# A change to a kernel

A Trainium2 kernel in raw Bass. Each change is traced through the code before it is run; then its result is given, and at the end why.

## The inputs

From the reference program:

~~~python
kernel_name = 'mk_xattn_ffn_d4_seqx_r8_6f2d93'
~~~

The reference program's inputs, by name, type and shape:

~~~text
x: float32 [1, 1024, 128]
ctx_1024: float32 [1, 6404, 128]
mask_BxSxS2_bf1: bool [1, 1024, 6404]
L0_xattn_Wq: float32 [128, 128]
L0_xattn_bq: float32 [128]
L0_xattn_Wk: float32 [128, 128]
L0_xattn_bk: float32 [128]
L0_xattn_Wv: float32 [128, 128]
L0_xattn_bv: float32 [128]
L0_xattn_Wo: float32 [128, 128]
L0_xattn_bo: float32 [128]
L0_ffn_w_gate: float32 [128, 8]
L0_ffn_c_fc: float32 [8, 128, 384]
L0_ffn_c_proj: float32 [8, 192, 128]
L1_xattn_W_q: float32 [128, 128]
L1_xattn_b_q: float32 [128]
L1_xattn_W_k: float32 [128, 128]
L1_xattn_b_k: float32 [128]
L1_xattn_W_v: float32 [128, 128]
L1_xattn_b_v: float32 [128]
L1_xattn_W_out: float32 [128, 128]
L1_xattn_b_out: float32 [128]
L1_ffn_norm_w: float32 [128]
L1_ffn_router_w: float32 [128, 8]
L1_ffn_w1: float32 [8, 128, 256]
L1_ffn_w3: float32 [8, 128, 256]
L1_ffn_w2: float32 [8, 256, 128]
L2_xattn_Wq: float32 [128, 128]
L2_xattn_Wk: float32 [128, 128]
L2_xattn_Wv: float32 [128, 128]
L2_xattn_Wo: float32 [128, 128]
L2_ffn_router_w: float32 [128, 8]
L2_ffn_router_b: float32 [8]
L2_ffn_expert_up: float32 [8, 512, 128]
L2_ffn_expert_down: float32 [8, 128, 512]
L3_xattn_W_q: float32 [128, 128]
L3_xattn_b_q: float32 [128]
L3_xattn_W_k: float32 [128, 128]
L3_xattn_b_k: float32 [128]
L3_xattn_W_v: float32 [128, 128]
L3_xattn_b_v: float32 [128]
L3_xattn_W_o: float32 [128, 128]
L3_xattn_b_o: float32 [128]
L3_ffn_Wr: float32 [8, 128]
L3_ffn_br: float32 [8]
L3_ffn_Wl1: float32 [8, 128, 512]
L3_ffn_bl1: float32 [8, 512]
L3_ffn_Wl2: float32 [8, 256, 128]
L3_ffn_bl2: float32 [8, 128]
L3_ffn_biases_N: float32 [8]
~~~

## The kernel

This version passes the check below. Parts that the changes do not touch are left out, as marked.

~~~python
from contextlib import ExitStack
import concourse.bass as bass
from concourse import mybir
ALU = mybir.AluOpType
ACT = mybir.ActivationFunctionType
AX = mybir.AxisListType
F32 = mybir.dt.float32
F16 = mybir.dt.float16
U32 = mybir.dt.uint32
U16 = mybir.dt.uint16
U8 = mybir.dt.uint8
I32 = mybir.dt.int32
P = 128
D = 128
T = 1024
NT = T // P
KEYS = 6404
HEADS, DH = 16, 8
HG = 4
NG = HEADS // HG
ROWS = P // HG
QB = 512
NQB = T // QB
QT = QB // P
KT = -(-KEYS // P)
CH = 512
NCH = -(-KEYS // CH)
VC = DH + 1
M_ROW = 3 * DH
M_SCALE = 64.0
SCALE = float(DH) ** -0.5
E = 8
EU = 4
CAPACITY = 512
MASKED = 32768.0
M_LEAST = -16384.0
FOLD = 4
PIECES = 16
CTX_PIECES = [(0, 2), (2, 6), (6, 10), (10, NCH)]
RING = 4
SIDE = 3
EARLY = 2
V_EARLY, MASK_EARLY = 5, 4
V_NORM, V_LOGITS = 6, 2
LAG = 1
FFN = [dict(fs=96, nk=2, gated=True, act=ACT.Silu, loops=1, alpha=1.0, beta=0.0),
       dict(fs=128, nk=2, gated=True, act=ACT.Silu, loops=2, alpha=1e-9, beta=1.0),
       dict(fs=128, nk=4, gated=False, act=ACT.Gelu, loops=1, alpha=1.0, beta=0.0),
       dict(fs=128, nk=2, gated=True, act=ACT.Silu, loops=1, alpha=0.0, beta=1.0)]
def keys_of(kt):
    return min(P, KEYS - kt * P)
def chunk_of(c):
    return min(CH, KEYS - c * CH)
class Count:
    def __init__(self, handle):
        self.handle, self.n = handle, 0
    def by(self, instruction, step=1):
        instruction.then_inc(self.handle, step)
        self.n += step
        return self.n
def build(nc, A, out):
    ctx = ExitStack()
    with ctx:
        def sb(name, shape, dt=F32):
            return ctx.enter_context(nc.sbuf_tensor(name, shape, dt))
        pe, act, dve, pool, sp = nc.tensor, nc.scalar, nc.vector, nc.gpsimd, nc.sync
        S = ctx.enter_context(nc.psum_tensor("scores", [P, 4, CH], F32))
        MX = ctx.enter_context(nc.psum_tensor("side", [P, SIDE, CH], F32))
        AV = ctx.enter_context(nc.psum_tensor("av", [P, CH], F32))
        MISC = MX[:, 2, :]
        ctxT = sb("ctxT", [P, KEYS])
        xs = sb("xs", [P, NT, D])
        xn = sb("xn", [P, NT, D])
        xnT = sb("xnT", [P, T])
        sq = sb("sq", [P, NT, D])
        stat = sb("stat", [P, 4, NT])
        KA = sb("KA", [P, KEYS], F16)
        KB = sb("KB", [P, KEYS], F16)
        V_all = sb("V_all", [P, KT, HEADS, VC])
        Vst = sb("Vst", [P, KT, HG, VC])
        Qst = sb("Qst", [P, NG, T], F16)
        QPa = sb("QPa", [P, HG, QB], F16)
        QPb = sb("QPb", [P, HG, QB], F16)
        prob = sb("prob", [P, RING, 2 * QB])
        kb32 = sb("kb32", [P, 2, CH])
        hi16 = sb("hi16", [P, 2, CH], F16)
        mpart = sb("mpart", [P, QT, HG, NCH])
        folds = prob[:].rearrange("p r c -> p (r c)").bitcast(F16).rearrange("p (u j c) -> p u j c", u=2, j=FOLD)
        mm = sb("mm", [P, QT, HG])
        Mx = sb("Mx", [P, QT, HG, ROWS])
        oS = sb("oS", [P, QB])
        rden = sb("rden", [P, QT, HG])
        o_tok = sb("o_tok", [P, NT, D])
        cst = sb("cst", [P, 3])
        ident = sb("ident", [P, P])
        upper = sb("upper", [P, P])
        ones = sb("ones", [P, P])
        iota = sb("iota", [P, E])
        aw = [dict(q=sb(f"Wq{i}", [P, NG, P]), k=sb(f"Wk{i}", [P, P]), v=sb(f"Wv{i}", [P, P]),
                   o=sb(f"Wo{i}", [P, P]), b=sb(f"bq{i}", [P, NG]), bk=sb(f"bk{i}", [P, 1]), r=sb(f"bvo{i}", [P, 2, P]))
# ... lines 101 to 103 left out
        kparts = nc.dram_tensor("kparts", [2, 2, P, KEYS], F16, kind="Internal").ap()
# ... lines 105 to 137 left out
        r1 = sb("r1", [P, 3, NT])
        names = ["seq", "score", "exp", "av", "mxs", "mxr", "qproj", "qsplit", "qstack", "kproj", "kcopy", "ksplit", "kput0", "kput1", "kget", "qready", "ostore",
                 "vstage", "avout", "otr", "dvs", "mtr", "proj", "evac", "stack", "h", "hact", "hready",
                 "y", "yread", "cur", "cwcur", "mload0", "mload1", "mload2", "mload3", "mconv0", "mconv1", "msum",
                 "pair", "copied", "folded"]
        handles = [ctx.enter_context(nc.semaphore("s_" + n)) for n in names]
        sem = {n: Count(h) for n, h in zip(names, handles)}
        cleared = range(min(h.num for h in handles), max(h.num for h in handles) + 1)
        assert len(cleared) == len(handles)
        d_const = Count(ctx.enter_context(nc.semaphore("d_const")))
        d_ctx = [Count(ctx.enter_context(nc.semaphore(f"d_ctx{i}"))) for i in range(len(CTX_PIECES))]
        d_stack = [Count(ctx.enter_context(nc.semaphore(f"d_stack{i}"))) for i in range(4)]
        d_attn = [Count(ctx.enter_context(nc.semaphore(f"d_attn{i}"))) for i in range(4)]
        d_ffn = [Count(ctx.enter_context(nc.semaphore(f"d_ffn{i}"))) for i in range(4)]
        d_out = Count(ctx.enter_context(nc.semaphore("d_out")))
        mask_n, mask_read = [0, 0], {}
        side = {"n": 0, "bank": 0, "read": {}}
        def side_bank(only=None):
            side["bank"] = b = side["n"] % SIDE if only is None else only
            side["n"] += 1
            wait(pe, *side["read"].get(b, ("seq", 0)))
            return MX[:, b, :]
        def side_read(name):
            side["read"][side["bank"]] = (name, sem[name].n)
        def barrier():
            nc.all_engine_barrier(sems_to_clear=cleared)
            for c in sem.values():
                c.n = 0
            mask_n[:] = [0, 0]
            mask_read.clear()
            side.update(n=0, read={})
        def wait(eng, name, value=None):
            value = sem[name].n if value is None else value
            if value > 0:
                eng.wait_ge(sem[name].handle, value)
        def after(eng):
            wait(eng, "seq")
            return eng
        def step(instruction):
            sem["seq"].by(instruction)
        def load_attn(l):
            w = aw[l % 2]
            for dst, src in ((w["q"], A[f"Wq{l}"]), (w["k"], A[f"Wk{l}"]), (w["v"], A[f"Wv{l}"]),
                             (w["o"], A[f"Wo{l}"]), (w["b"], A[f"bq{l}"]), (w["bk"], A[f"bk{l}"])):
                d_attn[l].by(sp.dma_start(dst[:], src), 16)
            d_attn[l].by(sp.dma_start(w["r"][:], A[f"bvo{l}"].partition_broadcast(P)), 16)
        def load_ffn(l):
            f = FFN[l]
            nin = f["fs"] * f["nk"] * (2 if f["gated"] else 1)
            d_ffn[l].by(sp.dma_start(Fin[:, :, 0:nin], A[f"Fin{l}"]), 16)
            d_ffn[l].by(sp.dma_start(Fout[0:f["fs"], :, 0:f["nk"], :], A[f"Fout{l}"]), 16)
# ... lines 189 to 196 left out
        def loaded(eng, c):
            eng.wait_ge(c.handle, c.n)
        for dst, src in ((xs, A["x"].rearrange("(t p) d -> p t d", p=P)), (cst, A["cst"]),
                         (ident, A["ident"]), (upper, A["upper"]), (ones, A["ones"])):
            d_const.by(sp.dma_start(dst[:], src), 16)
        d_const.by(sp.dma_start(iota[:], A["iota"].partition_broadcast(P)), 16)
        load_attn(0)
# ... lines 204 to 207 left out
        for buf in (QPa, QPb):
            pool.memset(buf[:].rearrange("p h q -> p (h q)").bitcast(F32), 0.0)
        pool.memset(V_all[:, :, :, DH:VC], 1.0)
        dve.memset(Mx[:], 0.0)
        dve.memset(KA[:].bitcast(F32), 0.0)
        barrier()
        def broadcast(ap, shape):
            return ap.broadcast_to(shape)
        def norm(dst, src, eps, centre=True, weight=None):
            full = [P, NT, D]
            cur = src
            if centre:
                step(after(dve).tensor_reduce(stat[:, 0, :], src[:], AX.X, ALU.add))
                step(after(dve).tensor_scalar(stat[:, 1, :], stat[:, 0, :], 1.0 / D, None, ALU.mult))
                step(after(dve).tensor_tensor(dst[:], src[:], broadcast(stat[:, 1, :].unsqueeze(2), full), ALU.subtract))
                cur = dst
            step(after(dve).tensor_tensor(sq[:], cur[:], cur[:], ALU.mult))
            step(after(dve).tensor_reduce(stat[:, 2, :], sq[:], AX.X, ALU.add))
            step(after(dve).tensor_scalar(stat[:, 1, :], stat[:, 2, :], 1.0 / D, eps, ALU.mult, ALU.add))
            step(after(act).activation(stat[:, 2, :], stat[:, 1, :], ACT.Sqrt))
            step(after(dve).reciprocal(stat[:, 3, :], stat[:, 2, :]))
            step(after(dve).tensor_tensor(dst[:], cur[:], broadcast(stat[:, 3, :].unsqueeze(2), full), ALU.mult))
            if weight is not None:
                step(after(dve).tensor_tensor(dst[:], dst[:], broadcast(weight[:].unsqueeze(1), full), ALU.mult))
        def transpose_tiles(dst, tile_of):
            for b in range(NQB):
                after(pe)
                for t in range(QT):
                    last = pe.transpose(S[:, b, t * P:(t + 1) * P], tile_of(b * QT + t), ident[:])
                step(last)
            step(after(act).activation(dst[:, 0:CH], S[:, 0, :], ACT.Copy))
            step(after(dve).tensor_copy(dst[:, CH:T], S[:, 1, :]))
        def stack_q(l, i):
            g, qb = i // NQB, i % NQB
            cols = slice(qb * QB, (qb + 1) * QB)
            psum = side_bank()
            sem["qproj"].by(pe.matmul(psum, aw[l % 2]["q"][:, g, :], xnT[:, cols], start=True, stop=True))
            wait(act, "qproj")
            wait(act, "qstack", i - 1)
            act.activation(hi16[:, i % 2, :], psum, ACT.Identity, bias=bq[:, 1, g:g + 1], scale=gamma)
            sem["qsplit"].by(act.activation(kb32[:, i % 2, :], psum, ACT.Identity, bias=bq[:, 0, g:g + 1], scale=beta))
            side_read("qsplit")
            wait(dve, "qsplit")
            sem["qstack"].by(dve.tensor_tensor(Qst[:, g, cols], kb32[:, i % 2, :], hi16[:, i % 2, :], ALU.add))
        def project_k(l, c, sub, only):
            w = chunk_of(c)
            cols = slice(c * CH, c * CH + w)
            slot, used = c % 2, 32 * (c // 2)
            bias = aw[l % 2]["bk"][:]
            bank = side_bank(only)[:, 0:w]
            sem["kproj"].by(pe.matmul(bank, aw[l % 2]["k"][:], ctxT[:, cols], start=True, stop=True))
            wait(act, "kproj")
            wait(act, f"kput{slot}", used)
            wait(act, "ksplit", c - 1)
            act.activation(hi16[:, slot, 0:w], bank, ACT.Identity, bias=bias)
            sem["kcopy"].by(act.activation(kb32[:, slot, 0:w], bank, ACT.Identity, bias=bias))
            side_read("kcopy")
            wait(sub, "kcopy")
            wait(sub, f"kput{slot}", used)
            sem["ksplit"].by(sub.tensor_tensor(lo16[:, slot, 0:w], kb32[:, slot, 0:w], hi16[:, slot, 0:w], ALU.subtract))
            wait(sp, "kcopy")
            wait(sp, "ksplit")
            for part, buf in enumerate((hi16, lo16)):
                sem[f"kput{slot}"].by(sp.dma_start(kparts[l % 2, part, :, cols], buf[:, slot, 0:w]), 16)
        def project_first_k():
            parts = (KB[:], prob[:].rearrange("p r c -> p (r c)").bitcast(F16)[:, 0:KEYS])
            bias = aw[0]["bk"][:]
            for d, (a, b) in zip(d_ctx, CTX_PIECES):
                loaded(pe, d)
                for c in range(a, b):
                    w = chunk_of(c)
                    cols = slice(c * CH, c * CH + w)
                    bank = side_bank()[:, 0:w]
                    sem["kproj"].by(pe.matmul(bank, aw[0]["k"][:], ctxT[:, cols], start=True, stop=True))
                    wait(act, "kproj")
                    wait(act, "ksplit", c - 1)
                    act.activation(parts[0][:, cols], bank, ACT.Identity, bias=bias)
                    sem["kcopy"].by(act.activation(kb32[:, c % 2, 0:w], bank, ACT.Identity, bias=bias))
                    side_read("kcopy")
                    wait(dve, "kcopy")
                    sem["ksplit"].by(dve.tensor_tensor(parts[1][:, cols], kb32[:, c % 2, 0:w], parts[0][:, cols],
                                                       ALU.subtract))
                wait(sp, "kcopy")
                wait(sp, "ksplit")
                cols = slice(a * CH, min(b * CH, KEYS))
                for part in range(2):
                    sem["kput0"].by(sp.dma_start(kparts[0, part, :, cols], parts[part][:, cols]), 16)
            put_k()
        def put_k():
            wait(sp, "kput0")
            wait(sp, "kput1")
        def get_stack(dst, l, g, count):
            for h in range(HG):
                for block, part in enumerate((0, 0, 1)):
                    row = ROWS * h + DH * block
                    count.by(sp.dma_start(dst[row:row + DH, :], kparts[l % 2, part, bass.ds(g * HG * DH + h * DH, DH), :]), 16)
        def mask_tile(kind, src, n, w):
            i = mask_n[kind]
            mask_n[kind] += 1
            slot = i % 2
            load, conv = f"mload{2 * kind + slot}", f"mconv{kind}"
            wait(sp, conv, i - 1)
            sem[load].by(sp.dma_start(m8[0:n, kind, slot, 0:w], src), 16)
            wait(pool, load)
            wait(pool, *mask_read.get((kind, slot), ("seq", 0)))
            sem[conv].by(pool.tensor_scalar(m16[0:n, kind, slot, 0:w], m8[0:n, kind, slot, 0:w], 1.0, MASKED,
                                            ALU.subtract, ALU.mult))
            wait(pe, conv)
            return m16[0:n, kind, slot, 0:w]
        def read_by(kind, name):
            mask_read[kind, (mask_n[kind] - 1) % 2] = (name, sem[name].n)
        ITEMS = [(qt, c, h) for qt in range(QT) for c in range(NCH) for h in range(HG)]
        def max_product(i, K, QPn, qb, masked, tile):
            qt, c, h = ITEMS[i]
            w = chunk_of(c)
            if masked and h == 0:
                first = (qb * QT + qt) * P
                tile[0] = mask_tile(1, A["mask"][first:first + P, c * CH:c * CH + w], P, w)
            bank = side_bank()[:, 0:w]
            ins = pe.matmul(bank, QPn[:, h, qt * P:(qt + 1) * P], K[:, c * CH:c * CH + w],
                            start=True, stop=not masked)
            if masked:
                ins = pe.matmul(bank, bigI[:], tile[0], start=False, stop=True)
            sem["mxs"].by(ins)
            if masked:
                read_by(1, "mxs")
            wait(dve, "mxs")
            sem["mxr"].by(dve.tensor_reduce(mpart[:, qt, h, c:c + 1], bank, AX.X, ALU.max))
            side_read("mxr")
        def phase(l, probs, ready_q, K, QP, nxt, kprep, pending, store_o, ring, qb, masked):
            softmax = l != 2
            pairs, only = (2, None) if softmax and nxt is not None else (3, SIDE - 1)
            first_score = sem["exp"].n
            items = []
            if nxt is not None and softmax:
                items = ITEMS
            mtile = [None]
            done = 0
            group_done = {}
            def max_item(i):
                if i == 0:
                    wait(pe, "qready", nxt[3])
                    wait(pe, "kget", nxt[2])
                max_product(i, nxt[0], nxt[1], 1 - qb, masked, mtile)
            mask16 = {}
            def scores(kt, half):
                n = keys_of(kt)
                if masked and half == 0:
                    mask16["tile"] = mask_tile(0, A["maskT"][kt * P:kt * P + n, qb * QB:(qb + 1) * QB], n, QB)
                r = ring["n"]
                ring["n"] += 1
                wait(pe, "exp", r - pairs + 1 if r >= first_score + pairs else first_score)
                if pairs == 3 and r % pairs == 2:
                    for b in range(2):
                        wait(pe, *side["read"].pop(b, ("seq", 0)))
                pair = S[:, 2 * (r % pairs):2 * (r % pairs) + 2, :] if r % pairs < 2 else MX[:, 0:2, :]
                if kt == 0 and half == 0:
                    wait(pe, "qready", ready_q)
                for i in range(2):
                    bank = pair[0:n, i, :]
                    ins = pe.matmul(bank, K[:, kt * P:kt * P + n], QP[:, 2 * half + i, :], start=True, stop=not masked)
                    if masked:
                        ins = pe.matmul(bank, bigI[0:n, 0:n], mask16["tile"], start=False, stop=True)
                sem["score"].by(ins)
                if masked:
                    read_by(0, "score")
                wait(act, "score")
                wait(act, "av", ring["owner"][r % RING])
                sem["exp"].by(act.activation(
                    probs[0:n, r % RING, :], pair[0:n].rearrange("p a b -> p (a b)"),
                    ACT.Exp if softmax else ACT.Sigmoid, scale=SCALE))
                group_done[2 * kt + half] = (sem["exp"].n, r)
            def attend(kt):
                n = keys_of(kt)
                wait(pe, "exp", group_done[2 * kt + 1][0])
                if kt == 0:
                    wait(pe, "avout")
                    wait(pe, "vstage")
                for h in range(HG):
                    slot = group_done[2 * kt + h // 2][1] % RING
                    ins = pe.matmul(AV[ROWS * h:ROWS * h + VC, :], Vst[0:n, kt, h, :],
                                    probs[0:n, slot, (h % 2) * QB:(h % 2) * QB + QB],
                                    start=kt == 0, stop=kt == KT - 1)
                sem["av"].by(ins)
                for half in range(2):
                    ring["owner"][group_done[2 * kt + half][1] % RING] = sem["av"].n
            def maxima(upto):
                nonlocal done
                while done < len(items) and done * (KT - EARLY) * 4 < len(items) * upto:
                    max_item(done)
                    done += 1
            for kt in range(KT + LAG):
                if kt < KT:
                    scores(kt, 0)
                    maxima(4 * kt + 2)
                    scores(kt, 1)
                    maxima(4 * kt + 3)
                    if kt == LAG - 1:
                        for p in pending:
                            p()
                        pending.clear()
                if kt >= LAG:
                    attend(kt - LAG)
                if kt < KT:
                    maxima(4 * kt + 4)
                if kprep and kt >= 3 and (kt - 3) % 3 == 0 and (kt - 3) // 3 < NCH:
                    project_k(l + 1, (kt - 3) // 3, pool, only)
                if kt == KT - EARLY and items:
                    finish_max(nxt[1], masked)
            def output():
                wait(act, "av", av_end)
                wait(act, "otr")
                sem["avout"].by(act.activation(oS[:], AV[:], ACT.Copy))
                wait(pe, "avout")
                bank = side_bank(only)
                for qt in range(QT):
                    ins = pe.transpose(bank[:, qt * P:(qt + 1) * P], oS[:, qt * P:(qt + 1) * P], ident[:])
                sem["otr"].by(ins)
                wait(dve, "otr")
                o = bank.rearrange("p (q h c) -> p q h c", q=QT, h=HG)
                dst = store_o()
                if softmax:
                    wait(dve, "ostore")
                    if masked:
                        sem["dvs"].by(dve.tensor_scalar(rden[:], o[:, :, :, DH], 1e-30, None, ALU.max))
                        wait(dve, "dvs")
                        sem["dvs"].by(dve.reciprocal(rden[:], rden[:]))
                    else:
                        sem["dvs"].by(dve.reciprocal(rden[:], o[:, :, :, DH]))
                    wait(dve, "dvs")
                    sem["ostore"].by(dve.tensor_tensor(dst, o[:, :, :, 0:DH],
                                                         broadcast(rden[:].unsqueeze(3), [P, QT, HG, DH]), ALU.mult))
                else:
                    sem["ostore"].by(dve.tensor_copy(dst, o[:, :, :, 0:DH]))
                side_read("ostore")
            av_end = sem["av"].n
            pending.append(output)
        def finish_max(QPn, masked):
            wait(dve, "mxr")
            sem["dvs"].by(dve.tensor_reduce(mm[:], mpart[:], AX.X, ALU.max))
            wait(dve, "dvs")
            wait(dve, "mtr")
            if masked:
                sem["dvs"].by(dve.tensor_scalar(mm[:], mm[:], M_LEAST * M_SCALE, None, ALU.max))
                wait(dve, "dvs")
            sem["dvs"].by(dve.tensor_scalar(Mx[:, :, :, M_ROW], mm[:], -1.0 / M_SCALE, None, ALU.mult))
            wait(pe, "dvs")
            bank = side_bank()
            for qt in range(QT):
                ins = pe.transpose(bank[:, qt * P:(qt + 1) * P], Mx[:, qt, :, :].rearrange("p h r -> p (h r)"), ident[:])
            sem["mtr"].by(ins)
            wait(dve, "mtr")
            wait(dve, "mxs")
            for h in range(HG):
                rows = slice(ROWS * h, ROWS * h + ROWS)
                sem["qready"].by(dve.tensor_tensor(QPn[rows, h, :], QPn[rows, h, :], bank[rows, :], ALU.add))
            side_read("qready")
        def fill(QPn, g, qb):
            flat = Qst[:].rearrange("p g t -> p (g t)")
            for h in range(HG):
                rows = slice(ROWS * h, ROWS * h + ROWS)
                sem["qready"].by(dve.tensor_copy(QPn[rows, h, :], flat[rows, bass.ds(g * T + qb * QB, QB)]))
        def stage_v(g):
            src = V_all[:].rearrange("p k h c -> p k (h c)")
            dst = Vst[:].rearrange("p k h c -> p k (h c)")
            w = HG * VC
            full = KT - 1
            pool.tensor_copy(dst[:, 0:full, :], src[:, 0:full, bass.ds(g * w, w)])
            n = keys_of(full)
            sem["vstage"].by(pool.tensor_copy(dst[0:n, full, :], src[0:n, full, bass.ds(g * w, w)]))
        def group(l, g, last, masked=False):
            ring = {"n": 0, "owner": [0] * RING}
            pending = []
            stage_v(g)
            if last and l < 3:
                for eng in (pe, act):
                    loaded(eng, d_attn[l + 1])
            if not last:
                get_stack(KB, l, g + 1, sem["kget"])
            fill(QPb, g, 1)
            q1 = sem["qready"].n
            def store(qb):
                def at():
                    return o_tok[:, qb * QT:(qb + 1) * QT, bass.ds(g * ROWS, ROWS)].rearrange("p q (h c) -> p q h c", h=HG)
                return at
            phase(l, prob, 0, KA, QPa, (KA, QPb, 0, q1), last and l < 3, pending, store(0), ring, 0, masked)
            ready = sem["qready"].n
            nxt = None
            if not last:
                wait(dve, "score")
                fill(QPa, g + 1, 0)
                nxt = (KB, QPa, sem["kget"].n, sem["qready"].n)
            phase(l, prob, ready, KA, QPb, nxt, False, pending, store(1), ring, 1, masked)
            for p in pending:
                p()
            if not last:
                wait(dve, "score")
                wait(dve, "kget")
                step(dve.tensor_copy(KA[:], KB[:]))
            elif l < 3:
                put_k()
            barrier()
        VJ = -(-KT // 4)
        def project_v(l, j, only=None):
            bank = side_bank(only)
            tiles = range(4 * j, min(4 * j + 4, KT))
            for kt in tiles:
                n = keys_of(kt)
                ins = pe.matmul(bank[0:n, (kt % 4) * P:(kt % 4 + 1) * P], ctxT[:, kt * P:kt * P + n],
                                aw[l % 2]["v"][:], start=True, stop=True)
            sem["proj"].by(ins)
            wait(act, "proj")
            for part in ([t for t in tiles if keys_of(t) == P], [t for t in tiles if keys_of(t) < P]):
                if part:
                    a, k, n = part[0], len(part), keys_of(part[0])
                    src = bank[0:n, (a % 4) * P:(a % 4 + k) * P].rearrange("p (k h c) -> p k h c", k=k, h=HEADS)
                    sem["evac"].by(act.activation(V_all[0:n, a:a + k, :, 0:DH], src, ACT.Copy))
            side_read("evac")
        def first_max(masked):
            tile = [None]
            wait(pe, "qready")
            for i in range(len(ITEMS)):
                max_product(i, KA, QPa, 0, masked, tile)
            finish_max(QPa, masked)
        def open_layer(l, extra):
            wait(pe, "qready")
            steps = []
            def fold(step_, *operands):
                wait(dve, "folded")
                sem["folded"].by(step_(*operands))
            def folds_of(u, qt, h, copied):
                buf = folds[:, u % 2]
                def halves(x, width):
                    return lambda: fold(dve.tensor_tensor, x[:, 0:width], x[:, 0:width], x[:, width:2 * width], ALU.max)
                flat = buf.rearrange("p j c -> p (j c)")
                w = FOLD * CH
                def first():
                    wait(dve, "copied", copied)
                    halves(flat, w)()
                todo = [first]
                while w > CH // 2:
                    w //= 2
                    todo.append(halves(flat, w))
                todo.append(lambda: fold(dve.tensor_reduce, mpart[:, qt, h, 0:2 * FOLD],
                                         flat[:, 0:w].rearrange("p (a b) -> p a b", a=2 * FOLD), AX.X, ALU.max))
                return todo
            folded = []
            for u, (qt, h) in enumerate((qt, h) for qt in range(QT) for h in range(HG)):
                if l == 0 and V_EARLY <= u + V_EARLY < VJ:
                    project_v(l, u + V_EARLY)
                if 0 < u < NG * NQB:
                    stack_q(l, u)
                for x in extra[u]:
                    x()
                for j in range(FOLD):
# ... lines 563 to 565 left out
                    for i in range(2):
                        c = 2 * j + i
                        ins = pe.matmul(pair[:, i, :], QPa[:, h, qt * P:(qt + 1) * P], KA[:, c * CH:(c + 1) * CH],
                                        start=True, stop=True)
                    sem["pair"].by(ins)
                    wait(act, "pair")
                    if u >= 2 and j == 0:
                        wait(act, "folded", folded[u - 2])
                    sem["copied"].by(act.activation(folds[:, u % 2, j, :], pair.rearrange("p a b -> p (a b)"), ACT.Copy,
                                                    scale=1.0 / M_SCALE))
                    if steps:
                        steps.pop(0)()
                    max_product((qt * NCH + 2 * FOLD + j) * HG + h, KA, QPa, 0, False, None)
                for c in range(3 * FOLD, NCH):
# ... lines 580 to 582 left out
                if u:
                    folded.append(sem["folded"].n)
                steps = folds_of(u, qt, h, sem["copied"].n)
            for x in steps:
# ... lines 587 to 591 left out
        def groups(l, masked):
            with nc.Fori(0, NG - 1) as g:
                group(l, g, False, masked)
            group(l, NG - 1, True, masked)
        MASK_N = KEYS * T // P // 2 // PIECES
        assert MASK_N * 2 * PIECES * P == KEYS * T and 257 * MASK_N < 1 << 24
        def sum_mask(i):
            flat = A["mask"].rearrange("(p r) k -> p (r k)", p=P)
            both = Vst[:].rearrange("p k h c -> p (k h c)").bitcast(U16)
            first = (i % 2) * (MASK_N + MASK_N % 2)
            buf = both[:, first:first + MASK_N]
            wait(sp, "msum", i - 1)
            sem[f"mload{i % 2}"].by(sp.dma_start(buf.bitcast(U8), flat[:, 2 * i * MASK_N:2 * (i + 1) * MASK_N]), 16)
            wait(act, f"mload{i % 2}")
            sem["msum"].by(act.activation(buf, buf, ACT.Copy, accum_out=msum[:, i:i + 1]))
        def count_mask():
            wait(dve, "msum")
            sem["dvs"].by(dve.tensor_reduce(mflag[:, 0:1], msum[:], AX.X, ALU.min))
            wait(dve, "dvs")
            sem["dvs"].by(dve.tensor_scalar(mflag[:, 1:2], mflag[:, 0:1], 257.0 * MASK_N, None, ALU.is_ge))
            wait(pe, "dvs")
            bank = side_bank()
            sem["msum"].by(pe.matmul(bank[:, 0:1], ones[:], mflag[:, 1:2], start=True, stop=True))
            wait(dve, "msum")
            sem["ostore"].by(dve.tensor_copy(mcount[:], bank[:, 0:1]))
            side_read("ostore")
        def masked_groups():
            step(after(dve).tensor_scalar(bigI[:], ident[:], MASKED, None, ALU.mult))
            fill(QPa, 0, 0)
            for t in range(NT):
# ... lines 622 to 624 left out
                wait(dve, "mload0")
                sem["msum"].by(dve.tensor_reduce(rowany[:, t:t + 1], u8, AX.X, ALU.max))
            barrier()
            first_max(True)
            barrier()
            groups(0, True)
            for kt in range(KT):
                n = keys_of(kt)
                last = pe.matmul(MISC[:, 0:HEADS * VC], ones[0:n, :], V_all[0:n, kt, :, :].rearrange("p h c -> p (h c)"),
                                 start=kt == 0, stop=kt == KT - 1)
            step(last)
            mean = MISC[:, 0:HEADS * VC].rearrange("p (h c) -> p h c", h=HEADS)[:, :, 0:DH]
            step(after(dve).tensor_scalar(vmean[:].rearrange("p (h c) -> p h c", h=HEADS), mean, 1.0 / KEYS, None, ALU.mult))
# ... lines 638 to 642 left out
        def attention(l):
            w = aw[l % 2]
            norm(xn, xs, 1e-5)
            transpose_tiles(xnT, lambda t: xn[:, t, :])
            for eng in (pe, act, dve, pool):
                loaded(eng, d_attn[l])
            for j, factor in enumerate((beta, gamma)):
# ... lines 650 to 662 left out
            if l == 0:
                for j in range(V_EARLY):
                    project_v(0, j)
                for i in range(MASK_EARLY):
                    sum_mask(i)
            for eng in (pe, dve):
                loaded(eng, d_stack[l])
            for t in range(QT):
                last = pe.matmul(AV[:, t * P:(t + 1) * P], zeros[:], zeros[:], start=True, stop=True)
            sem["proj"].by(last)
            wait(dve, "qstack")
            fill(QPa, 0, 0)
            if l != 2:
                open_layer(l, [[lambda i=i: sum_mask(i)] if l == 0 and i >= MASK_EARLY else [] for i in range(PIECES)])
            else:
                for i in range(1, NG * NQB):
                    stack_q(l, i)
# ... lines 680 to 682 left out
            if l == 0:
# ... lines 684 to 686 left out
                with nc.Else():
                    masked_groups()
            else:
                groups(l, False)
            if l != 2:
                step(after(dve).tensor_tensor(o_tok[:], o_tok[:], broadcast(w["r"][:, 0, :].unsqueeze(1), [P, NT, D]), ALU.add))
            transpose_tiles(xnT, lambda t: o_tok[:, t, :])
            for b in range(NQB):
                after(pe)
                for t in range(QT):
                    tt = b * QT + t
                    last = pe.matmul(MX[:, b, t * P:(t + 1) * P], xnT[:, tt * P:(tt + 1) * P], w["o"][:],
                                     start=True, stop=True)
                step(last)
            for b in range(NQB):
                src = MX[:, b, :].rearrange("p (t d) -> p t d", d=D)
                part = xs[:, b * QT:(b + 1) * QT, :]
                step(after(dve).tensor_tensor(part, part, src, ALU.add))
            step(after(dve).tensor_tensor(xs[:], xs[:], broadcast(w["r"][:, 1, :].unsqueeze(1), [P, NT, D]), ALU.add))
            barrier()
        def route(l, beside):
            f = FFN[l]
            full = [P, NT, E]
            L = MISC[:, 0:NT * E].rearrange("p (t e) -> p t e", e=E)
            after(pe)
            for t in range(NT):
                last = pe.matmul(L[:, t, :], xnT[:, t * P:(t + 1) * P], Wg[:], start=True, stop=True)
            step(last)
            logits = sem["seq"].n
            for x in beside[:V_LOGITS]:
                x()
            wait(dve, "seq", logits)
            if l >= 2:
                step(after(dve).tensor_tensor(lg[:], L, broadcast(rbias[:, 0, :].unsqueeze(1), full), ALU.add))
            else:
                step(after(dve).tensor_copy(lg[:], L))
            by = lg
            if l == 3:
                step(after(dve).tensor_tensor(sel[:], lg[:], broadcast(rbias[:, 1, :].unsqueeze(1), full), ALU.add))
                by = sel
            after(dve)
            for t in range(NT):
                last = dve.max(top[:, t, :], by[:, t, :])
            step(last)
            after(dve)
            for t in range(NT):
                last = dve.max_index(idx[:, t, :], top[:, t, :], by[:, t, :])
            step(last)
            step(after(dve).tensor_copy(idf[:, :, 0:2], idx[:, :, 0:2]))
            io = broadcast(iota[:].unsqueeze(1), full)
            step(after(dve).tensor_tensor(msk[:], io, broadcast(idf[:, :, 0:1], full), ALU.is_equal))
            step(after(dve).tensor_tensor(t1[:], io, broadcast(idf[:, :, 1:2], full), ALU.is_equal))
            step(after(dve).tensor_tensor(msk[:], msk[:], t1[:], ALU.add))
            step(after(dve).tensor_reduce(r1[:, 0, :], lg[:], AX.X, ALU.max))
            step(after(dve).tensor_tensor(t1[:], lg[:], broadcast(r1[:, 0, :].unsqueeze(2), full), ALU.subtract))
            step(after(act).activation(t2[:], t1[:], ACT.Exp))
            for x in beside[V_LOGITS:]:
# ... lines 744 to 750 left out
            if l == 0:
# ... lines 752 to 759 left out
                step(after(dve).tensor_tensor(t1[:], t1[:], t2[:], ALU.mult))
            step(after(dve).tensor_tensor(cw[:], t1[:], broadcast(r1[:, 1, :].unsqueeze(2), full), ALU.mult))
        def experts(l, four):
            f = FFN[l]
            fs, nk, gated = f["fs"], f["nk"], f["gated"]
            nin = fs * nk * (2 if gated else 1)
            flat = Fin[:].rearrange("p e c -> p (e c)")
            w_read = {}
            def stage(k):
                wait(pool, "h", w_read.get(k - 2, 0))
                name, eng = ("cur", pool) if k else ("cwcur", dve)
                sem[name].by(eng.tensor_copy(FinCur[:, k % 2, 0:nin], flat[:, bass.ds((four * EU + k) * 512, nin)]))
                return name, sem[name].n
            staged = {0: stage(0), 1: stage(1)}
            sem["cwcur"].by(dve.tensor_copy(cwCur[:], cw[:, :, bass.ds(four * EU, EU)]))
            if l == 3:
                b1f = b1[:].rearrange("p e c -> p (e c)")
                sem["cwcur"].by(dve.tensor_copy(b1Cur[:].rearrange("p a b -> p (a b)"),
                                                b1f[:, bass.ds(four * EU * 4, EU * 4)]))
            wait(act, "cwcur")
            wait(dve, "cwcur")
# ... lines 781 to 783 left out
            def finish(unit, k, b, hbuf, ready):
# ... lines 785 to 787 left out
                for t in range(QT):
                    for j in range(nk):
                        ins = pe.matmul(bank[:, t * P:(t + 1) * P], hT[0:fs, hbuf, j, t * P:(t + 1) * P],
                                        outf[0:fs, bass.ds(four * EU * 4 * D + (k * 4 + j) * D, D)],
                                        start=j == 0, stop=j == nk - 1)
                sem["y"].by(ins)
                wait(dve, "y")
                for t in range(QT):
# ... lines 796 to 800 left out
            for k in range(EU):
                wait(pe, *staged[k])
                for b in range(NQB):
                    hb = unit % 2
                    tok = slice(b * CH, (b + 1) * CH)
                    for j in range(nk):
                        sides = ([j, nk + j] if gated else [j])
                        q = n_act % 2
                        wait(pe, "hready", n_act - 1)
                        for s, col in enumerate(sides):
                            ins = pe.matmul(S[0:fs, 2 * q + s, :], FinCur[:, k % 2, col * fs:(col + 1) * fs], xnT[:, tok],
                                            start=True, stop=True)
                        sem["h"].by(ins)
                        wait(act, "h")
                        wait(act, "y", unit - 1)
                        bias = b1Cur[:, k, j:j + 1] if l == 3 else 0.0
                        if gated:
                            wait(act, "hready", n_act - 1)
                            sem["hact"].by(act.activation(gA[0:fs, q, :], S[0:fs, 2 * q, :], f["act"], bias=bias))
                            wait(dve, "hact")
                            if l == 3:
                                ins = dve.scalar_tensor_tensor(hT[0:fs, hb, j, :], S[0:fs, 2 * q + 1, :],
                                                               b1Cur[:, k, nk + j:nk + j + 1], gA[0:fs, q, :],
                                                               ALU.add, ALU.mult)
                            else:
                                ins = dve.tensor_tensor(hT[0:fs, hb, j, :], S[0:fs, 2 * q + 1, :], gA[0:fs, q, :],
                                                        ALU.mult)
                        else:
                            ins = act.activation(hT[0:fs, hb, j, :], S[0:fs, 2 * q, :], f["act"])
                        sem["hready"].by(ins)
                        n_act += 1
                    if todo:
                        todo.pop(0)()
                    ready = sem["hready"].n
                    def later(unit=unit, k=k, b=b, hb=hb, ready=ready):
                        finish(unit, k, b, hb, ready)
                    todo.append(later)
                    unit += 1
                w_read[k] = sem["h"].n
# ... lines 840 to 844 left out
        def ffn(l):
            f = FFN[l]
            if l < 3:
                get_stack(KA, l + 1, 0, d_stack[l + 1])
            for eng in (pe, dve, act, pool):
                loaded(eng, d_ffn[l])
            state = xs
            v_turns = [lambda j=j: project_v(l + 1, j, j % 2) for j in range(VJ if l < 3 else 0)]
            for x in v_turns[:V_NORM]:
                x()
# ... lines 855 to 858 left out
            for loop in range(f["loops"]):
                if l == 1:
                    norm(xn, zs, 1e-6, centre=False, weight=normw)
                transpose_tiles(xnT, lambda t: xn[:, t, :])
                route(l, v_turns[V_NORM:] if loop == 0 else [])
                if l == 3:
                    for b in range(NQB):
                        after(pe)
                        for t in range(QT):
                            last = pe.transpose(S[0:E, b, t * P:(t + 1) * P], cw[:, b * QT + t, :], ident[:])
                        step(last)
                        step(after(dve).tensor_copy(cwT[:, b * CH:(b + 1) * CH], S[0:E, b, :]))
                    for b in range(NQB):
                        after(pe)
                        for t in range(QT):
                            tt = b * QT + t
                            last = pe.matmul(S[:, b, t * P:(t + 1) * P], cwT[:, tt * P:(tt + 1) * P], b2[:],
                                             start=True, stop=True)
                        step(last)
                        step(after(dve).tensor_copy(yacc[:, b * QT:(b + 1) * QT, :],
                                                    S[:, b, :].rearrange("p (t d) -> p t d", d=D)))
                else:
                    step(after(dve).memset(yacc[:], 0.0))
                barrier()
# ... lines 883 to 887 left out
        zeros = sb("zeros", [P, P])
        pool.memset(zeros[:], 0.0)
        for eng in (pe, act, dve, pool):
            loaded(eng, d_const)
        barrier()
# ... lines 893 to 901 left out
def _layout(i):
# ... lines 903 to 911 left out
    def stack(w):
        s = np.zeros((D, NG, HG, 4, DH), f)
        s[:, :, :, 0:3, :] = w.reshape(D, NG, HG, 1, DH)
        return s.reshape(D, NG, P)
    for l, (pre, ns) in enumerate(names):
        wq, bq, wk, bk, wv, bv, wo, bo = (np.zeros(D, f) if n == "-" else np.asarray(i[pre + n]) for n in ns.split())
        a[f"Wq{l}"], a[f"Wk{l}"] = stack(wq.T), wk.T
        a[f"Wv{l}"], a[f"Wo{l}"] = wv.T, wo.T
# ... lines 920 to 948 left out
def kernel(**inputs):
# ... lines 950 to 954 left out
    for name, a in _layout(inputs).items():
        arrays[f"in_{name}"] = a
        args[name] = nc.dram_tensor(f"in_{name}", a.shape, _mybir.dt.from_np(a.dtype), kind="ExternalInput").ap()
    out = nc.dram_tensor("out_x", (T, D), _mybir.dt.from_np(arrays["in_x"].dtype), kind="ExternalOutput").ap()
# ... lines 959 to 962 left out
~~~

## The check

Each version is built for the chip and then run in the instruction-level simulator with its race detector on. The run must end, and the outputs must be finite and agree with the reference within bounds. A version can fail by a data race, a semaphore race, a deadlock, NaN or inf, wrong values, a read of memory that it has not written, or a refusal by the build. The simulator fills memory that was never written with NaN and refuses most reads of bytes that still belong to an earlier tile.

## Change 1, to the kernel above

~~~diff
--- before.py
+++ after.py
@@ -40,8 +40,9 @@
 RING = 4
 SIDE = 3
 EARLY = 2
-V_EARLY, MASK_EARLY = 5, 4
+V_EARLY, MASK_EARLY = 10, 2
 V_NORM, V_LOGITS = 6, 2
+V_FIRST = 8
 LAG = 1
 FFN = [dict(fs=96, nk=2, gated=True, act=ACT.Silu, loops=1, alpha=1.0, beta=0.0),
        dict(fs=128, nk=2, gated=True, act=ACT.Silu, loops=2, alpha=1e-9, beta=1.0),
@@ -337,7 +338,8 @@
         def phase(l, probs, ready_q, K, QP, nxt, kprep, pending, store_o, ring, qb, masked):
             softmax = l != 2
             pairs, only = (2, None) if softmax and nxt is not None else (3, SIDE - 1)
-            first_score = sem["exp"].n
+            drained = sem["exp"].n if ring["pairs"] != pairs else 0
+            ring["pairs"] = pairs
             items = []
             if nxt is not None and softmax:
                 items = ITEMS
@@ -356,7 +358,7 @@
                     mask16["tile"] = mask_tile(0, A["maskT"][kt * P:kt * P + n, qb * QB:(qb + 1) * QB], n, QB)
                 r = ring["n"]
                 ring["n"] += 1
-                wait(pe, "exp", r - pairs + 1 if r >= first_score + pairs else first_score)
+                wait(pe, "exp", max(r - pairs + 1, drained))
                 if pairs == 3 and r % pairs == 2:
                     for b in range(2):
                         wait(pe, *side["read"].pop(b, ("seq", 0)))
@@ -382,7 +384,7 @@
                 wait(pe, "exp", group_done[2 * kt + 1][0])
                 if kt == 0:
                     wait(pe, "avout")
-                    wait(pe, "vstage")
+                wait(pe, "vstage", 1 if kt < V_FIRST else 2)
                 for h in range(HG):
                     slot = group_done[2 * kt + h // 2][1] % RING
                     ins = pe.matmul(AV[ROWS * h:ROWS * h + VC, :], Vst[0:n, kt, h, :],
@@ -402,10 +404,8 @@
                     maxima(4 * kt + 2)
                     scores(kt, 1)
                     maxima(4 * kt + 3)
-                    if kt == LAG - 1:
-                        for p in pending:
-                            p()
-                        pending.clear()
+                    if kt in (LAG - 1, LAG) and pending:
+                        pending.pop(0)()
                 if kt >= LAG:
                     attend(kt - LAG)
                 if kt < KT:
@@ -414,10 +414,11 @@
                     project_k(l + 1, (kt - 3) // 3, pool, only)
                 if kt == KT - EARLY and items:
                     finish_max(nxt[1], masked)
-            def output():
+            def drain_av():
                 wait(act, "av", av_end)
                 wait(act, "otr")
                 sem["avout"].by(act.activation(oS[:], AV[:], ACT.Copy))
+            def output():
                 wait(pe, "avout")
                 bank = side_bank(only)
                 for qt in range(QT):
@@ -441,7 +442,7 @@
                     sem["ostore"].by(dve.tensor_copy(dst, o[:, :, :, 0:DH]))
                 side_read("ostore")
             av_end = sem["av"].n
-            pending.append(output)
+            pending.extend([drain_av, output])
         def finish_max(QPn, masked):
             wait(dve, "mxr")
             sem["dvs"].by(dve.tensor_reduce(mm[:], mpart[:], AX.X, ALU.max))
@@ -472,11 +473,14 @@
             dst = Vst[:].rearrange("p k h c -> p k (h c)")
             w = HG * VC
             full = KT - 1
-            pool.tensor_copy(dst[:, 0:full, :], src[:, 0:full, bass.ds(g * w, w)])
+            for a, b in ((0, V_FIRST), (V_FIRST, full)):
+                ins = pool.tensor_copy(dst[:, a:b, :], src[:, a:b, bass.ds(g * w, w)])
+                if a == 0:
+                    sem["vstage"].by(ins)
             n = keys_of(full)
             sem["vstage"].by(pool.tensor_copy(dst[0:n, full, :], src[0:n, full, bass.ds(g * w, w)]))
         def group(l, g, last, masked=False):
-            ring = {"n": 0, "owner": [0] * RING}
+            ring = {"n": 0, "owner": [0] * RING, "pairs": 2}
             pending = []
             stage_v(g)
             if last and l < 3:
@@ -498,13 +502,13 @@
                 fill(QPa, g + 1, 0)
                 nxt = (KB, QPa, sem["kget"].n, sem["qready"].n)
             phase(l, prob, ready, KA, QPb, nxt, False, pending, store(1), ring, 1, masked)
-            for p in pending:
-                p()
             if not last:
                 wait(dve, "score")
                 wait(dve, "kget")
                 step(dve.tensor_copy(KA[:], KB[:]))
-            elif l < 3:
+            for p in pending:
+                p()
+            if last and l < 3:
                 put_k()
             barrier()
         VJ = -(-KT // 4)
~~~

### Trace

1. The diff, in order.
 - `V_EARLY, MASK_EARLY = 10, 2` moves layer 0's V projections and mask sums between `attention` and `open_layer`. It touches side banks, `V_all`, the `Vst` scratch, `proj`, `evac`, `msum` and `mload0/1`.
 - `V_FIRST = 8` is a new constant.
 - `phase` replaces `first_score` by `drained`, kept through `ring["pairs"]`. This touches waits on `exp`, S banks 0-3 and MX banks 0-1.
 - `attend` waits on `vstage` at 1 or 2.
 - `pending` is popped one entry at kt 0 and one at kt 1.
 - `output` is split into `drain_av` (AV, oS, `avout`) and `output` (side bank, `otr`, `ostore`).
 - `stage_v` uses three copies and two increments.
 - `group` copies KB to KA before the remaining pending work runs.

2. V and mask counts. KT = 51 with 4 keys in the last tile, VJ = 13, and NCH = 13. The early loop runs j = 0..9. In `open_layer`, `V_EARLY <= u + V_EARLY < VJ` holds for u = 0, 1, 2, giving j = 10, 11, 12, so each j runs once. `sum_mask` runs for i = 0, 1 early and for i = 2..15 in `extra[u]`, with u reaching 15, so each also runs once. Slot reuse is held by `wait(sp, "msum", i - 1)`: piece 2 waits for 1, which is piece 0's read. Early V now reads ctxT up to tile 39. `project_first_k` has `loaded(pe, d)` for all pieces, but its call site is in left-out lines, so that ordering stays open and carries no verdict.

3. `stage_v` and `attend`. The copies cover tiles 0..7, 8..49 and 50. The first increments `vstage` to 1 and the last to 2. Tiles below 8 wait for 1 and the others wait for 2. Does 2 cover the middle copy, which has no increment? The Trainium skill gives GpSimd as strict FIFO per Q7 core, and an instruction's completion needs a signal from all eight cores, idle ones included. The third copy's increment therefore follows each core's share of the second. Only one source of increments can supply the value 1. This closes.

4. `wait(pe, "exp", max(r - pairs + 1, drained))`. `exp` and `ring["n"]` both start at 0 in a group, since `barrier()` clears the count. Exp r leaves count r+1.
 - With two pairs, r reuses the pair of r-2, whose exp gives r-1, and the wait is r-1.
 - With three pairs, r-3 gives r-2, and the wait is r-2.
 - In a non-last group, phase 2 begins at r = 102 and waits for 101. Pair 0 was last used by r = 100, so this is correct.
 - In layer 2 both phases use three pairs. `drained` is 0, and r = 102 waits for 100, which is exp 99, the same pair.
 - In a last group of a softmax layer, phase 2 changes from 2 to 3 pairs with `drained` = 102. r = 102, 103 and 104 all wait for 102.
 The score buffers themselves are ordered against earlier scores.

5. QPa and KA. `fill(QPa, g + 1, 0)` still follows `wait(dve, "score")`. Phase 2's first matmul waits for `qready` at `ready`. The final KA copy waits for `score`, after all KA readers, and for `kget`; phase 2's maxima read KB only. Moving it ahead of the pending output makes no cycle, because PE and ACT reach `output` without needing that copy. This closes.

6. The pending split in non-last groups. After phase 1, `pending` is [drain_av, output]. Phase 2 pops `drain_av` at kt 0, after r = 103, and `output` at kt 1, after r = 105 and before `attend(0)`. `attend(0)` waits for `avout`, so AV is read before it is overwritten. `av_end` was set by phase 1's `attend(50)`, already issued. With two pairs, MX is used only through `side_bank`, so any bank is guarded by `side["read"]`. This closes with no deadlock.

7. The split in the last group of layers 0 and 1. Which side bank does phase 1's `output` take? It calls `side_bank(only)`, where `only` belongs to phase 1's closure. Phase 1 has softmax and `nxt` set, so `only = None`, and the bank is `side["n"] % 3`. Phase 2 has `nxt = None`, so it uses three pairs, the third being `MX[:, 0:2, :]`.

8. Count of `side["n"]`. The barrier resets it to 0. The maxima take 4·13·4 = 208 banks; at kt = 48, upto = 196 makes `done * 196 < 208 * 196` run to 208. `project_k` runs for kt = 3, 6, ..., 39, which is 13 calls with `only = None`. `finish_max` takes one. The total is 222, and phase 2 takes none before `output`. 222 % 3 = 0, so the transposes go to MX bank 0. In layer 3 there are no `project_k` calls: 209 % 3 = 2, which is outside the pair. Layer 2 forces bank 2.

9. Phase 2 of that group by hand.
 - r = 102 uses S 0-1 and r = 103 uses S 2-3. Then ACT drains AV.
 - kt = 1: r = 104, and 104 % 3 = 2, so the scores go to MX banks 0-1. Before them, `side["read"].pop(b, ...)` removes the entries of banks 0 and 1.
 - r = 105 uses S 0-1 and waits for `exp` at 103, which is only exp 102.
 - `output`: PE waits for `avout`. ACT's order is exp 102, exp 103, drain, exp 104, so `avout` precedes exp 104.
 - `side_bank(None)` picks bank 0. Its `get` finds nothing after the pop, so the wait value is 0 and no wait is emitted.
 - `pe.transpose(bank[:, qt * P:(qt + 1) * P], ...)` writes all 512 columns of MX bank 0.
 Does any wait order exp 104 before this write? The next PE wait that could cover it is in `attend(0)` or at r = 106 (`exp` at 104), and both come later and neither covers exp 104, whose count is 105. Nothing orders the read.

10. Before the change, `output` was issued at kt 0, ahead of r = 104. The pop at r = 104 then waited for its `ostore` read, which protected the bank. The delay to kt 1 reverses that order. The reverse hazard also exists: the score in bank 0 may be replaced before exp 104 reads it. The Trainium skill also names TensorE writing a bank while ScalarE reads it as a PSUM collision.

11. Forecast. The certain fault is the unordered pair in the last group of layer 0: PE's output transpose into MX bank 0 against ACT's `activation` of score 104 from MX banks 0-1. Wrong probabilities would follow, but the race detector should meet the conflicting accesses first. The other printed changes close. A data race is expected.

Verdict before the run: it fails with a data race (chance of passing: 4 in 100).

### Result

The version produced NaN or inf.

~~~text
NonfiniteError: dt.float32@side_set:[[1536, 128], [1, 1024]]_acted has 2288 nonfinite elements, 1.74560546875%
~~~

## Trying a fix

Step 9 found it: `side` is MX, whose 1536 columns are three banks, and the 1024 columns read are `MX[:, 0:2, :]`, score 104's pair. The 2288 nonfinite results fit transposed AV sums passing through `Exp`. The delayed `output` needs a bank outside that pair.

~~~diff
--- before.py
+++ after.py
@@ -421,5 +421,5 @@
             def output():
                 wait(pe, "avout")
-                bank = side_bank(only)
+                bank = side_bank(SIDE - 1)
                 for qt in range(QT):
                     ins = pe.transpose(bank[:, qt * P:(qt + 1) * P], oS[:, qt * P:(qt + 1) * P], ident[:])
~~~

Bank 2 is never part of a score pair, so score 104 and its `Exp` keep banks 0 and 1 to themselves. In groups that rotate the banks, `side_bank` still waits for bank 2's last recorded reader, and `side_read` records `ostore` for the next user; `side["n"]` advances as before. The split drain, the staged V copies and the early KA copy keep their orderings. What remains is a hidden fault in the left-out lines around the larger `V_EARLY`. Chance of passing: 88 in 100.

The patched version passed the check.

The run confirms that taking `output` off banks 0 and 1 clears the failure, though not on a chip, where the patched version was not run. It cures the fault and keeps the split drain. It gives up bank rotation for `output` in groups that rotate, so those transposes may wait for a later reader of bank 2. Choosing the bank from the phase in which `output` runs would also mend it. The message does not single out score 104; later scores use that pair too.

## Why change 1 failed

The deciding rule is in the code: a bank's writer must wait for its last reader. `side_bank` knows only the readers recorded in `side["read"]`, and an `Exp` of the third score pair is not recorded there. Before the change, `output` ran while that pair was still free, and the pop before score 104 waited for its `ostore`.

A chip would be harmed too (not run): nothing orders the two, and the Trainium skill's PSUM page makes a TensorE write beside a ScalarE read of one bank and quadrant a collision with wrong data.

The trace in hindsight. Steps 7 to 10 reach the real cause; step 11 went wrong with "the race detector should meet the conflicting accesses first". It assumed, unchecked, that the race report precedes every value check. Its "Wrong probabilities would follow" is true, but it did not ask whether they stay finite.

The printed code gave a warning: `oS` is copied before `rden` divides it, `V_all[:, :, :, DH:VC]` is 1.0, and the victim instruction is `ACT.Exp`, so large sums can overflow. How large they are on these inputs was not derivable by hand, so NaN or inf was a strong rival to the data race as the reported result, not a certainty.

Step 10's "reverse hazard" is no second fault: a score replaced before exp 104 reads it is the same write-after-read as in step 9. The counts 222, 209 and the `exp` waits recount correctly, and the patched version passed with those waits unchanged.

To carry over. When deferred work is moved past a point where a bank pool changes its use, check whether its bank choice comes from the old phase and whether the guard entry was already popped. When an unordered write can feed `Exp`, ask what the stray values become, since overflow may be reported instead of the race.
